# Log-space gated recurrent layer followed by a GRU layer with residuals

A Trainium2 kernel in raw Bass, and a series of changes to it. Each change is traced through the code, then its result is given.

The first layer runs in 32 half chunks: TensorE multiplies operands split into a high and a low part, ScalarE applies the gate functions, and VectorE scans along time. Its output goes to a DRAM scratch tensor in 16 chunks of batch rows and comes back in chunks of 8 time steps. The second layer is a GRU over 128 steps, and the input projections of later chunks are made in between. Chunks 4 to 14 use seven block products, four of them on sums held in `TA` and `TB`; the other chunks use plain products. Every engine has its own instruction stream, and semaphore counts order the engines' accesses to the shared SBUF and PSUM buffers.

## The inputs

The reference program's inputs, by name, type and shape:

~~~text
x: float32 [64, 128, 512]
cond_1024: float32 [64, 512]
L0_cond_W_f: float32 [512, 512]
L0_cond_b_f: float32 [512]
L0_cond_W_i: float32 [512, 512]
L0_cond_b_i: float32 [512]
L0_cond_W_h: float32 [512, 512]
L0_cond_b_h: float32 [512]
L1_cond_W_z: float32 [512, 512]
L1_cond_U_z: float32 [512, 512]
L1_cond_C_z: float32 [512, 512]
L1_cond_b_z: float32 [512]
L1_cond_W_r: float32 [512, 512]
L1_cond_U_r: float32 [512, 512]
L1_cond_C_r: float32 [512, 512]
L1_cond_b_r: float32 [512]
L1_cond_W: float32 [512, 512]
L1_cond_U: float32 [512, 512]
L1_cond_C: float32 [512, 512]
L1_cond_b: float32 [512]
~~~

## The kernel

This version passes the check below. Parts that the changes do not touch are left out, as marked.

~~~python
from contextlib import ExitStack
import concourse.bass as bass
from concourse import mybir
F32 = mybir.dt.float32
F32R = mybir.dt.float32r
F16 = mybir.dt.float16
BF16 = mybir.dt.bfloat16
I32 = mybir.dt.int32
ALU = mybir.AluOpType
ACT = mybir.ActivationFunctionType
AX = mybir.AxisListType
P = 128
KT = 4
B = 64
T = 128
NCH = 16
BC = B // NCH
TC = T // NCH
NQ = 2 * NCH
EPS = 1e-8
HS = 2.0 ** 14
EXPONENT = 0x7F800000
FLOOR = 2.0 ** -90
FLOOR1 = 2.0 ** -40
WIDE = 3
EARLY = NCH - 2
LOOK = 4
LAST_LOOK = 9
PARTS = TC // 2
WARM = 14
JOINT = 2 * TC
QUICK = 4
TURNS = 7
SUMS = (6, 10, 14)
LAST = (3, 6, 7)
PRODUCTS = ((0, 0), (1, 0), (0, 1))
def build(nc, x, cond, w1, b1, w2, u2, c2, b2, out):
    ctx = ExitStack()
    with ctx:
        def sb(name, n, dt=F32):
            return ctx.enter_context(nc.sbuf_tensor(name, [P, n], dt))
        def sem(name):
            return ctx.enter_context(nc.semaphore(name))
        x1d = nc.dram_tensor("x1_scratch", [P, KT, NCH, BC * T], F32, kind="Internal").ap()
        w_at = -(-nc.sbuf_base // 32) * 32
        W = sb("W", 3 * 2 * KT * 512, F32R)[:, :].rearrange("p (g h k n) -> p g h k n", g=3, h=2, k=KT)
        WF = W.bitcast(F32)
        xs_at = -(-nc.sbuf_base // 32) * 32
        XS = sb("XS", 2 * 2 * KT * 512, F32R)[:, :].rearrange("p (s h k n) -> p s h k n", s=2, h=2, k=KT)
        XF = XS.bitcast(F32)
        wh_at = -(-nc.sbuf_base // 32) * 32
        WH1 = sb("WH1", 3 * 2 * KT * 512, F16)[:, :].rearrange("p (g h k n) -> p g h k n", g=3, h=2, k=KT)
        def over(name, offset, n, dt=F32):
            return nc.alloc_sbuf_tensor_at(name, [P, n], dt, offset=offset)[:, :]
        raw01 = sb("raw01", 2 * 2048)
        AR = sb("AR", 16768)
        stage = [AR[:, 12288:14336], AR[:, 14336:16384]]
        raw = [stage[0], raw01[:, 0:2048], raw01[:, 2048:4096], over("raw3", xs_at + 8192, 2048)]
        HB = [over("HB0", xs_at, 2048), over("HB1", xs_at + 8192, 2048)]
        XH = [over(f"XH{i}", xs_at + 16384 + 8192 * i, 4096, F16).rearrange("p (h k n) -> p h k n", h=2, k=KT) for i in range(2)]
# ... lines 61 to 65 left out
        MK = AR[:, 11264:11776]
        W2 = over("W2", w_at, 12288, F16).rearrange("p (i h k n) -> p i h k n", i=3, h=2, k=KT)
        U = over("U", w_at + 24576, 12288, F16).rearrange("p (g h k n) -> p g h k n", g=3, h=2, k=KT)
        CW = over("CW", w_at + 24576, 6144).rearrange("p (g k n) -> p g k n", g=3, k=KT)
        XB = [a.rearrange("p (h k n) -> p h k n", h=2, k=KT) for a in (stage[1].bitcast(F16), over("XB1", xs_at + 16384, 4096, F16))]
        XP = [a.rearrange("p (g e n) -> p g e n", g=3, e=KT) for a in (over("XP0", wh_at, 6144), AR[:, 0:6144])]
        YL = AR[:, 6144:8192].rearrange("p (t e b) -> p t e b", t=TC, e=KT)
        Lb = sb("Lb", 8 * 129)[:, :]
        Ls = Lb.rearrange("p (s t) -> p s t", t=129)
        LT = AR[:, 11776:12288].rearrange("p (c j r t) -> p c j r t", c=2, j=2, t=TC)
        SW = [a.rearrange("p (h k n) -> p h k n", h=2, k=KT)
              for a in (over("SW0", xs_at, 4096, F16), AR[:, 8192:10240].bitcast(F16), AR[:, 10240:12288].bitcast(F16))]
        sw_from = [AR[:, 6144:8192], over("SWfrom", xs_at + 24576, 2048), AR[:, 6144:8192]]
        XT = [a.rearrange("p (h m k n) -> p h m k n", h=2, m=3, k=2)
              for a in (over("XT0", xs_at + 24576, 3072, F16), AR[:, 6144:7680].bitcast(F16))]
        Y1, Y2 = over("Y1", xs_at + 24576 + 6144, 512), AR[:, 7680:8192]
        TA, TB = (Lb[:, i * 512:(i + 1) * 512].rearrange("p (k n) -> p k n", k=2) for i in range(2))
        DV = AR[:, 16384:16768].rearrange("p (g e b) -> p g e b", g=3, e=2)
        CT = sb("CT", KT * B)[:, :].rearrange("p (k b) -> p k b", k=KT)
        B1 = sb("B1", 12)[:, :].rearrange("p (g e) -> p g e", g=3)
        B2 = sb("B2", 12)[:, :].rearrange("p (g e) -> p g e", g=3)
        V = sb("V", 12 * B)[:, :].rearrange("p (g e b) -> p g e b", g=3, e=KT)
# ... lines 88 to 91 left out
        ST = sb("ST", 10 * KT * B)
# ... lines 93 to 96 left out
        HL, RL = (sb(n, 2 * KT * B, F16)[:, :].rearrange("p (e s b) -> p e s b", e=KT, s=2) for n in ("HL", "RL"))
        hhi, hlo, rhi, rlo = HL[:, :, 0], HL[:, :, 1], RL[:, :, 0], RL[:, :, 1]
        ps = [ctx.enter_context(nc.psum_tensor(f"ps{i}", [P, 512], F32)) for i in range(8)]
        W1F, W1I, W1H, UZ, UR, UH, CR, CZ, WR, WZ, CH, WH = range(12)
        staged = [*w1, *u2, c2[1], c2[0], w2[1], w2[0], c2[2], w2[2]]
        STAGE = {W1F: 0, W1I: 1, WR: 0, WZ: 1, WH: 0, UZ: 1, UR: 0, UH: 1}
        SPLIT = (WR, WZ, WH, UZ, UR, UH)
        W1_SPLIT = (W1H, W1F, W1I)
        X1, W1S, REST, XS0 = 6, 7, 10, 11
        def stage_at(n):
            return x1c[1] if n == W1H else stage[STAGE[n]]
        def stage_k(n):
            return stage_at(n).rearrange("p (k n) -> p k n", k=KT)
        def x_landed(c):
            return d_x[c % 3], 16 * (c // 3 + (c % 3 > 0))
        DIRECT = (0, 1, 2, NCH - 3, NCH - 1)
        def directs(q):
            return sum(p // 2 in DIRECT for p in range(q + 1))
        def sums_added(c):
            return 16 * sum(b not in DIRECT and b % 2 == c % 2 for b in range(c + 1))
        def x1_whole(c):
            if c == NCH - 1:
                return s_x1, directs(NQ - 1)
            return (d_add[c % 2], 16 * (c // 2 + 1)) if c in DIRECT else (d_sum[c % 2], sums_added(c))
        def by_k(a):
            return a.rearrange("p (k n) -> p k n", k=KT)
        def half256(a, half):
            return a[:, :, half * 256:(half + 1) * 256]
        W1_ORDER = [(g, half) for half in range(2) for g in range(3)]
        C_ORDER = (1, 2, 0)
        C_STAGE = {1: CR, 2: CH, 0: CZ}
        C_PAIR = {2 * WIDE + 2: 1, 2 * WIDE + 3: 2, 2 * WIDE + 4: 0}
        W2_ORDER = (1, 0, 2)
        B_ORDER = (0, 2, 1)
        def split_place(r):
            return W2[:, r] if r < 3 else U[:, SPLIT[r] - UZ]
        def split_turn(q):
            r, s = divmod(q - 2 * WIDE, 4)
            return (r, s) if 0 <= r < 6 else (None, None)
        def scaled_turn(q):
            r, s = split_turn(q)
            c = (q + 3) // 2
            return ([W1S + 2, W1S] if q == 1 else [W1S + 1] if q == 2 else []) + ([r] if s == 1 else []) \
                + ([XS0 + c] if q % 2 and WIDE <= c < NCH else []) + ([X1] if q == NQ - 4 else [])
        SCALED = [i for q in range(NQ) for i in scaled_turn(q)]
        def scaled(i):
            return SCALED.index(i) + 1
        def scale(i):
            return slice(i, i + 1)
# ... lines 146 to 186 left out
        def pair_order(q):
            if q == 0:
                return ((0, 0), (0, 1), (1, 0), (1, 1), (2, 0), (2, 1))
            return ((0, 0), (1, 0), (0, 1), (1, 1), (2, 0), (2, 1))
# ... lines 191 to 197 left out
        def bank(*group):
            return place[group] % 8
        def emptied(i):
            kind, n = groups[i]
            if kind == "v":
                return s_v, C_ORDER.index(n) + 1
            if kind in ("a", "b"):
                return (s_xpa, n + 1) if kind == "a" else (s_xpb, KT * (n + 1))
            return (s_ni if kind == 2 else s_sig[kind]), n + 1
        def wait_bank(e, *group):
            if place[group] >= 8:
                e.wait_ge(*emptied(place[group] - 8))
        def slot(n):
            return slice((n % 2) * 512, (n % 2 + 1) * 512)
        def segments(n):
            return range(4 * (n % 2), 4 * (n % 2) + 4)
        R, C, Z, PB = (0, 1), (2, 3), 4, (5, 6, 7)
        def by_seven(j):
            return QUICK <= j < NCH - 1
# ... lines 217 to 220 left out
        def turn(j, g, m):
            return turns.index((j, g, m))
        def products_of(i):
            return 3 * KT * (KT if turns[i][0] == NCH - 1 else 1)
        def of_seven(i, *ms):
            return 0 <= i < len(turns) and by_seven(turns[i][0]) and turns[i][2] in ms
        def turns_of(j):
            return [i for i in range(len(turns)) if turns[i][0] == j]
        def by_act(i):
            return of_seven(i, 0, 4)
# ... lines 231 to 234 left out
        def preloads(i, m):
            return sum(of_seven(n, m) for n in range(i + 1))
        def bank_ready(i):
            if of_seven(i, 1):
                return s_prev, preloads(i, 1)
            if of_seven(i, 3):
                return s_predv, preloads(i, 3)
            return (s_xa, xa_count[i - 3]) if by_act(i - 3) else (s_xp, xp_count[i - 3])
# ... lines 243 to 250 left out
        def look(t):
            j = t // TC
            return LAST_LOOK if j >= NCH - 2 else 2 * LOOK if by_seven(j + 1) else LOOK
        def complete(items):
            return [i for i, n in items if n == products_of(i) - 1]
        def done_first(t):
            return complete(fills_of_step(t)[:look(t)]) if t >= 0 else []
        def done_second(t):
            return complete(fills_of_step(t)[look(t):]) if t >= 0 else []
        def xp_ready(t, g):
            j, tt = divmod(t, TC)
            if j < NCH - 1:
                return xp_count[turn(j, g, TURNS - 1 if by_seven(j) else KT - 1)]
            return xp_count[turn(j, g, tt // 2)] - (1 - tt % 2)
        def halves_of(j):
            return sum(TURNS if by_seven(c) else KT for c in range(1, j + 1))
        BLOCKS = (1, 0, 3, 4, 5, 2, 6)
        SUM_ORDER = (3, 0, 6, 2)
        def summed(j, m):
            return 4 * (j - QUICK) + SUM_ORDER.index(m) + 1
        def is_joint(t, g):
            return t < JOINT and g == 0
        CE = EARLY * BC
        def x1_rows(j, e, a, b):
            return x1d[:, e, a:b].rearrange("p c (b j t) -> p (c b) j t", j=NCH, t=TC)[:, :, j]
        def raw_rows(j, e, a, b):
            return raw[j % 4].rearrange("p (e n t) -> p e n t", e=KT, t=TC)[:, e, a * BC:b * BC]
        def by_step(a, n):
            return a.rearrange("p (n t) -> p t n", n=n)
        def chunks(j):
            return slice(0, CE * TC if j < 2 else 512)
        def x1_split(j, h, e):
            v, y = raw[j % 4][:, e * 512:(e + 1) * 512], XB[j % 2][:, h, e]
            if j < NCH - 1:
                return v[:, chunks(j)], y[:, chunks(j)]
            return by_step(v, B), y.rearrange("p (t n) -> p t n", t=TC)
        def blocks_of(j, m):
            y, z = XB[j % 2].rearrange("p h k (u n) -> p h k u n", u=2), XT[j % 2]
            return {0: (TB, z[:, :, 0]), 1: (x1_block(j, 0, 0), y[:, :, 0:2, 0]), 2: (TB, y[:, :, 0:2, 1]), 3: (TA, z[:, :, 1]),
                    4: (x1_block(j, 1, 0), y[:, :, 2:4, 0]), 5: (x1_block(j, 1, 1), y[:, :, 2:4, 1]), 6: (TA, z[:, :, 2])}[m]
        def x1_block(j, kk, half):
            return raw[j % 4].rearrange("p (k n t) -> p k n t", k=KT, t=TC)[:, 2 * kk:2 * kk + 2, :, 4 * half:4 * half + 4]
        def by_4(a):
            return a.rearrange("p (n t) -> p n t", t=TC // 2)
        def by_k4(a):
            return a.rearrange("p k (n t) -> p k n t", t=TC // 2)
        def by_e(a):
            return a.rearrange("p (e n) -> p e n", e=2)
        def xp_block(j, g, ee, half):
            return XP[j % 2][:, g, 2 * ee:2 * ee + 2].rearrange("p e (u n) -> p e u n", u=2)[:, :, half]
        LATE = [(j, c) for j in range(2) for c in (EARLY, EARLY + 1)]
        def late_src(j, c):
            return LT[:, c % 2, j].rearrange("p (e b) t -> p e (b t)", e=KT)
        def late_dst(h, j, c):
            return XB[j][:, h, :, c * 32:(c + 1) * 32]
        def two(a, h):
            return a[:, 2 * h:2 * h + 2]
# ... lines 308 to 310 left out
            def load_w1(i):
                g, half = W1_ORDER[i]
                sp.dma_start(half256(stage_k(g), half), half256(by_k(staged[g]), half)).then_inc(d_w1[i], 16)
            def load_stage(n):
                sp.dma_start(stage_at(n), staged[n]).then_inc(d_stage[n], 16)
# ... lines 316 to 326 left out
            def load_early(j, a, b):
                for e in range(KT):
                    sp.dma_start(raw_rows(j, e, a, b), x1_rows(j, e, a, b)).then_inc(d_early[j], 16)
            def store_x1(c):
                sp.wait_ge(*x1_whole(c))
                sp.dma_start(x1d[:, :, c, :], x1c[c % 2].rearrange("p (e n) -> p e n", e=KT)).then_inc(d_x1d[c % 2], 16)
# ... lines 333 to 364 left out
            def load_x1(j):
                sp.dma_start(raw[j % 4].rearrange("p (m t) -> p m t", t=TC),
                             x1d.rearrange("p e c (b j t) -> p (e c b) j t", j=NCH, t=TC)[:, :, j]).then_inc(d_x1r[j % 4], 16)
            load_x1(2)
            load_x1(3)
            def load_sw(i):
                sp.dma_start(sw_from[i], staged[(WR, WZ, WH)[i]]).then_inc(d_sw[i], 16)
# ... lines 372 to 395 left out
        def _(act):
            def w1_hi(i):
                g, half = W1_ORDER[i]
                act.wait_ge(d_w1[i], 16)
                act.activation(half256(W[:, g, 0], half), half256(stage_k(g), half), ACT.Copy).then_inc(s_w1hi, 1)
            w1_hi(0)
            for i, k in enumerate((0, 2)):
                act.wait_ge(d_x0[i], 16)
                act.activation(XS[:, 0, 0, k:k + 2], by_k(xbuf[0])[:, k:k + 2], ACT.Copy).then_inc(s_x0hi, 1)
            for i in range(1, 6):
                w1_hi(i)
            def x_hi(c):
# ... lines 408 to 410 left out
                if c < WIDE:
                    act.activation(XS[:, c % 2, 0], by_k(xbuf[c % 3]), ACT.Copy).then_inc(s_xhi, 1)
                    return
                act.wait_ge(s_up, scaled(XS0 + c))
                act.activation(XH[c % 2][:, 0], by_k(xbuf[c % 3]), ACT.Copy, scale=up[:, scale(XS0 + c)]).then_inc(s_xhi, 1)
            def w1_magnitudes(g):
                act.activation(WH1[:, g, 0], stage_k(g), ACT.Abs, accum_out=mx[:, scale(W1S + g)]).then_inc(s_maxw, 1)
            def w1x_hi(i):
                g = W1_SPLIT[i]
                act.wait_ge(s_up, scaled(W1S + g))
                act.activation(WH1[:, g, 0], stage_k(g), ACT.Copy, scale=up[:, scale(W1S + g)]).then_inc(s_w1xhi, 1)
            def magnitudes(r):
                act.wait_ge(d_stage[SPLIT[r]], 16)
                if r >= 3:
                    act.wait_ge(s_cmm, 3)
                act.activation(split_place(r)[:, 0], stage_k(SPLIT[r]), ACT.Abs, accum_out=mx[:, scale(r)]).then_inc(s_maxw, 1)
            def split_hi(r, half):
                k = slice(2 * half, 2 * half + 2)
                act.wait_ge(s_up, scaled(r))
                act.activation(split_place(r)[:, 0, k], stage_k(SPLIT[r])[:, k], ACT.Copy, scale=up[:, scale(r)]).then_inc(s_shi, 1)
            def early_hi():
                act.wait_ge(d_early[0], 2 * 16 * KT)
                act.wait_ge(s_slo, 12)
                act.wait_ge(s_up, scaled(X1))
                for e in range(KT):
                    v, high = x1_split(0, 0, e)
                    act.activation(high, v, ACT.Copy, scale=up[:, scale(X1)]).then_inc(s_ehi, 1)
            def x1_hi(j, i):
                if i == 0:
# ... lines 440 to 446 left out
                if by_seven(j):
                    m = BLOCKS[i]
                    if m in SUM_ORDER:
                        act.wait_ge(s_xs, summed(j, m))
                    v, halves = blocks_of(j, m)
                    if m in SUM_ORDER:
                        act.activation(halves[:, 0], v, ACT.Copy, scale=up[:, scale(X1)]).then_inc(s_x1hi, 1)
                        return
                    for k in range(2):
# ... lines 456 to 458 left out
                v, high = x1_split(j, 0, i)
                act.activation(high, v, ACT.Copy, scale=up[:, scale(X1)]).then_inc(s_x1hi, 1)
            def sw_hi(i, k):
                act.wait_ge(s_sws, 4 * (i + 1))
                act.activation(SW[i][:, 0, k], by_k(sw_from[i])[:, k], ACT.Copy, scale=up[:, scale(i)]).then_inc(s_swhi, 1)
            def put(i, v, done):
                g = turns[i][1]
                gi = W2_ORDER.index(g)
                act.activation(by_4(ps[PB[i % 3]][:, :]),
                               v.rearrange("p e b -> p (e b)").unsqueeze(2).to_broadcast([P, 2 * B, TC // 2]), ACT.Copy, scale=ux1[:, gi:gi + 1]).then_inc(done, 1)
            def put_v(i):
                act.wait_ge(s_ux1, 1)
                act.wait_ge(s_xp, xp_count[i - 3])
                put(i, V[:, turns[i][1], 0:2], s_prev)
            def take(i):
                j, g, m = turns[i]
                gi = W2_ORDER.index(g)
                act.wait_ge(s_prj, i + 1)
                if m == 4:
                    act.activation(xp_block(j, g, 0, 0), by_e(ps[PB[i % 3]][:, :]), ACT.Copy, scale=dx1[:, gi:gi + 1]).then_inc(s_xa, 1)
                    return
                if of_seven(i - 1, 6):
                    act.wait_ge(s_xp, xp_count[i - 1])
                act.wait_ge(s_dv, 1)
                act.wait_ge(s_dx1, 1)
                act.activation(Y1, ps[PB[i % 3]][:, :], ACT.Copy, scale=dx1[:, gi:gi + 1]).then_inc(s_xa, 1)
                act.wait_ge(s_xa, xa_count[i])
                put(i + 3, DV[:, g], s_predv)
            def sigmoids(q):
                F, I = Fb[q % 2], Ib[q % 2]
                for n in (2 * q, 2 * q + 1):
                    e = n % KT
                    if n == 0:
                        act.wait_ge(d_b1, 16)
                    c = q // 2
                    back = [dx[:, c, g:g + 1] if c >= WIDE else 1.0 for g in range(2)]
                    if c >= WIDE:
                        act.wait_ge(s_dx, c - WIDE + 1)
# ... lines 497 to 506 left out
            def logs(q):
                F, G = Fb[q % 2], Gb[q % 2]
                act.wait_ge(s_fe, q + 1)
                act.activation(F, F, ACT.Ln).then_inc(s_lnf, 1)
                act.activation(G, G, ACT.Ln).then_inc(s_lng, 1)
            def exps(q):
                G = Gb[q % 2]
# ... lines 514 to 564 left out
            act.preload_act_table_set("sigmoid_and_others")
            act.wait_ge(s_up, scaled(X1))
            for c in (EARLY, EARLY + 1):
                act.wait_ge(*x1_whole(c))
                v = x1c[c % 2].rearrange("p (r j t) -> p j r t", j=NCH, t=TC)[:, 0:2]
                act.activation(LT[:, c % 2], v, ACT.Copy).then_inc(s_late, 1)
            for j, c in LATE:
                act.wait_ge(s_late, c - EARLY + 1)
                if j == 1:
                    act.wait_ge(s_mm[2], 4 * (NCH - 1))
                act.activation(late_dst(0, j, c), late_src(j, c), ACT.Copy, scale=up[:, scale(X1)]).then_inc(s_lasthi, 1)
            for e in range(KT):
                x1_hi(1, e)
            for t in range(T):
                j, tt = divmod(t, TC)
                u = t - 1
                if t == 0:
                    act.wait_ge(s_xpa, 12)
                    act.wait_ge(s_xpb, KT * (B_ORDER.index(0) + 1))
                    act.activation(zg, XP[0][:, 0, :, 0:B], ACT.Sigmoid).then_inc(s_z, 1)
                    act.wait_ge(s_xpb, KT * (B_ORDER.index(2) + 1))
                    for h in range(2):
                        act.activation(two(hg, h), two(XP[0][:, 2, :, 0:B], h), ACT.Tanh).then_inc(s_hh, 1)
                    act.wait_ge(s_t1, 2)
                else:
# ... lines 590 to 608 left out
                if t >= 2:
                    act.wait_ge(s_y, t - 1)
                act.activation(hn[t % 2], Hst[t % 2], ACT.Copy, scale=1.0 / HS).then_inc(s_hn, 1)
                for i in done_second(t):
                    if by_act(i):
# ... lines 614 to 623 left out
        def _(dve):
            dve.memset(HL, 0.0).then_inc(s_hzero, 1)
            def w1_lo(i):
                g, half = W1_ORDER[i]
                dve.wait_ge(s_w1hi, i + 1)
                dve.tensor_tensor(half256(W[:, g, 1], half), half256(stage_k(g), half), half256(WF[:, g, 0], half),
                                  ALU.subtract).then_inc(s_w1lo, 1)
# ... lines 631 to 637 left out
            def w1h_largest():
                dve.tensor_reduce(mx[:, scale(W1S + 2)], stage_at(W1H), AX.X, ALU.max, apply_absolute_value=True).then_inc(s_maxh, 1)
            def x_largest(c):
                if c:
                    dve.wait_ge(*x_landed(c))
                dve.tensor_reduce(mx[:, scale(XS0 + c)], xbuf[c % 3], AX.X, ALU.max, apply_absolute_value=True).then_inc(s_maxx, 1)
            def rest_largest():
                dve.wait_ge(d_b1, 16)
                dve.wait_ge(d_cond, 16)
                dve.tensor_reduce(bound[:, 0:1], B1[:, 2], AX.X, ALU.max, apply_absolute_value=True).then_inc(s_rest, 1)
                dve.tensor_reduce(bound[:, 1:2], CT.rearrange("p k b -> p (k b)"), AX.X, ALU.max,
                                  apply_absolute_value=True).then_inc(s_rest, 1)
                dve.wait_ge(s_rest, 2)
                dve.tensor_tensor(mx[:, scale(REST)], bound[:, 0:1], bound[:, 1:2], ALU.add).then_inc(s_rest, 1)
            w1h_largest()
            x_largest(0)
            def gates(q):
                F, I, G = Fb[q % 2], Ib[q % 2], Gb[q % 2]
                dve.wait_ge(s_sig[0], 2 * q + 2)
                dve.wait_ge(s_sig[1], 2 * q + 2)
                if q >= 2:
                    dve.wait_ge(*((s_x1, directs(q - 2)) if (q - 2) // 2 in DIRECT else (s_s, q - 1)))
                dve.scalar_tensor_tensor(out=G, in0=F, scalar=EPS, in1=I, op0=ALU.add, op1=ALU.add).then_inc(s_gs, 1)
                dve.wait_ge(s_gs, q + 1)
                dve.scalar_tensor_tensor(out=F, in0=G, scalar=EPS, in1=F, op0=ALU.mult, op1=ALU.add).then_inc(s_fe, 1)
            def candidate(n):
                i, e = Ib[n // 2 % 2][:, slot(n)], n % KT
# ... lines 665 to 670 left out
                dve.scalar_tensor_tensor(out=i, in0=ps[bank(2, n)][:, :], scalar=(B1[:, 2] if c < WIDE else bx[:, c])[:, e:e + 1],
                                         in1=i, op0=ALU.add, op1=ALU.mult).then_inc(s_ni, 1)
            def scan_logs(q):
                F, G = Fb[q % 2], Gb[q % 2]
# ... lines 675 to 682 left out
                dve.wait_ge(s_scanl, q + 1)
                dve.tensor_tensor(g8, Ls[:, :, 0:T], g8, ALU.add).then_inc(s_arg, 1)
            def hidden(q):
                I, G = Ib[q % 2], Gb[q % 2]
# ... lines 687 to 701 left out
                for n in (2 * q, 2 * q + 1):
                    if c in DIRECT:
                        dve.tensor_tensor_scan(G[:, slot(n)], MK, I[:, slot(n)], 0.0, ALU.mult, ALU.add).then_inc(s_scanh, 1)
                        continue
                    y = HB[c % 2][:, h * 1024:(h + 1) * 1024]
                    dve.tensor_tensor_scan(y[:, slot(n)], MK, I[:, slot(n)], 0.0, ALU.mult, ALU.add).then_inc(s_scanh, 1)
            def finish(q):
                c, h = divmod(q, 2)
                g = Gb[q % 2]
                dve.wait_ge(s_scanh, 2 * q + 2)
                if c == NCH - 1:
                    dve.wait_ge(*x_landed(c))
                    dve.tensor_tensor(g, g, xbuf[c % 3][:, h * 1024:(h + 1) * 1024], ALU.add).then_inc(s_px, 1)
                    dve.wait_ge(s_px, h + 1)
                dve.wait_ge(s_h0, q + 1)
                o = x1c[c % 2][:, h * 1024:(h + 1) * 1024]
                dve.tensor_tensor(o, o, g, ALU.add).then_inc(s_x1, 1)
            def x_lo(c):
                dve.wait_ge(s_xhi, c)
                if c < WIDE:
                    dve.tensor_tensor(XS[:, c % 2, 1], by_k(xbuf[c % 3]), XF[:, c % 2, 0], ALU.subtract).then_inc(s_xlo, 1)
                else:
                    dve.scalar_tensor_tensor(out=XH[c % 2][:, 1], in0=by_k(xbuf[c % 3]), scalar=up[:, scale(XS0 + c)],
                                             in1=XH[c % 2][:, 0], op0=ALU.mult, op1=ALU.subtract).then_inc(s_xlo, 1)
            def exponent(i):
                c, n = scale(i), scaled(i)
# ... lines 728 to 743 left out
                dve.wait_ge(s_inv, n)
                dve.tensor_scalar(up[:, c], er[:, c], 2.0 / least, 2.0 ** 13 / room, ALU.min, ALU.mult).then_inc(s_up, 1)
                if i >= XS0:
                    dve.wait_ge(s_dn, n)
                    dve.tensor_scalar(dx[:, i - XS0], dn[:, W1S:W1S + 3], dn[:, c], None, ALU.mult).then_inc(s_dx, 1)
                    dve.wait_ge(s_up, n)
                    dve.tensor_scalar(bx[:, i - XS0], B1[:, 2], up[:, scale(W1S + 2)], up[:, c], ALU.mult, ALU.mult).then_inc(s_bx, 1)
                if i == X1:
                    dve.wait_ge(s_dn, n)
                    dve.tensor_scalar(dx1[:, :], dn[:, 0:3], dn[:, c], None, ALU.mult).then_inc(s_dx1, 1)
                    dve.wait_ge(s_up, n)
                    dve.tensor_scalar(ux1[:, :], up[:, 0:3], up[:, c], None, ALU.mult).then_inc(s_ux1, 1)
            def x1_bound():
                dve.wait_ge(s_allx, NCH)
                dve.tensor_reduce(bound[:, 2:3], ag[:, XS0:XS0 + NCH], AX.X, ALU.max).then_inc(s_bound, 1)
                dve.tensor_scalar(bound[:, 3:4], ag[:, scale(W1S + 2)], 2.0 * KT * P, 2.0, ALU.mult, ALU.add).then_inc(s_bound, 1)
                dve.wait_ge(s_restall, 1)
                dve.tensor_scalar(bound[:, 0:1], ag[:, scale(REST)], 2.0, None, ALU.mult).then_inc(s_bound, 1)
                dve.wait_ge(s_bound, 3)
                dve.tensor_tensor(bound[:, 1:2], bound[:, 2:3], bound[:, 3:4], ALU.mult).then_inc(s_bound, 1)
                dve.wait_ge(s_bound, 4)
                dve.tensor_tensor(ag[:, scale(X1)], bound[:, 1:2], bound[:, 0:1], ALU.add).then_inc(s_bound, 1)
            def w1x_lo(i):
                g = W1_SPLIT[i]
                dve.wait_ge(s_w1xhi, i + 1)
                dve.scalar_tensor_tensor(out=WH1[:, g, 1], in0=stage_k(g), scalar=up[:, scale(W1S + g)], in1=WH1[:, g, 0],
                                         op0=ALU.mult, op1=ALU.subtract).then_inc(s_w1xlo, 1)
            def split_lo(r, half):
                k = slice(2 * half, 2 * half + 2)
                dve.wait_ge(s_shi, 2 * r + half + 1)
                dve.scalar_tensor_tensor(out=split_place(r)[:, 1, k], in0=stage_k(SPLIT[r])[:, k], scalar=up[:, scale(r)],
                                         in1=split_place(r)[:, 0, k], op0=ALU.mult, op1=ALU.subtract).then_inc(s_slo, 1)
            def early_lo():
                for e in range(KT):
                    dve.wait_ge(s_ehi, e + 1)
                    (v, high), (_, low) = x1_split(0, 0, e), x1_split(0, 1, e)
                    dve.scalar_tensor_tensor(out=low, in0=v, scalar=up[:, scale(X1)], in1=high,
                                             op0=ALU.mult, op1=ALU.subtract).then_inc(s_elo, 1)
            def x1_lo(j, i):
                dve.wait_ge(s_x1hi, halves_of(j - 1) + i + 1)
                if by_seven(j):
                    v, halves = blocks_of(j, BLOCKS[i])
                    high, low = halves[:, 0], halves[:, 1]
                    if BLOCKS[i] not in SUM_ORDER:
                        for k in range(2):
                            op = dve.scalar_tensor_tensor(out=by_4(low[:, k]), in0=v[:, k], scalar=up[:, scale(X1)],
                                                          in1=by_4(high[:, k]), op0=ALU.mult, op1=ALU.subtract)
                        op.then_inc(s_x1lo, 1)
                        return
                else:
                    (v, high), (_, low) = x1_split(j, 0, i), x1_split(j, 1, i)
                dve.scalar_tensor_tensor(out=low, in0=v, scalar=up[:, scale(X1)], in1=high,
                                         op0=ALU.mult, op1=ALU.subtract).then_inc(s_x1lo, 1)
            def x1_sum(j, m):
                n = summed(j, m)
                dve.wait_ge(s_x1lo, halves_of(j - 1) + {3: 0, 0: 0, 6: BLOCKS.index(3) + 1, 2: BLOCKS.index(0) + 1}[m])
                if m == 3:
                    dve.wait_ge(d_x1r[j % 4], 16 * ((j + 2) // 4))
                else:
                    dve.wait_ge(s_xs, n - 1)
                o, a, b, op = {3: (TA, x1_block(j, 1, 1), x1_block(j, 0, 1), ALU.subtract),
                               0: (TB, by_k4(TA), x1_block(j, 0, 0), ALU.add),
                               6: (TA, x1_block(j, 1, 0), by_k4(TB), ALU.subtract),
                               2: (TB, x1_block(j, 0, 1), x1_block(j, 0, 0), ALU.subtract)}[m]
                for k in range(2):
                    last = dve.tensor_tensor(by_4(o[:, k]), a[:, k], b[:, k], op)
                last.then_inc(s_xs, 1)
            def sw_sums(i, part):
                a11, a21, a12, a22 = (by_k(sw_from[i])[:, 2 * k:2 * k + 2, 256 * e:256 * e + 256] for k in range(2) for e in range(2))
                if part == 0:
                    dve.wait_ge(d_sw[i], 16)
                    dve.tensor_tensor(a22, a21, a22, ALU.add).then_inc(s_sws, 1)
                    dve.wait_ge(s_sws, 4 * i + 1)
                    dve.tensor_tensor(a21, a11, a21, ALU.subtract).then_inc(s_sws, 1)
                else:
                    dve.wait_ge(s_sws, 4 * i + 2)
                    dve.tensor_tensor(a11, a22, a11, ALU.subtract).then_inc(s_sws, 1)
                    dve.wait_ge(s_sws, 4 * i + 3)
                    dve.tensor_tensor(a12, a12, a11, ALU.subtract).then_inc(s_sws, 1)
            def sw_lo(i, k):
                dve.wait_ge(s_swhi, KT * i + k + 1)
                dve.scalar_tensor_tensor(out=SW[i][:, 1, k], in0=by_k(sw_from[i])[:, k], scalar=up[:, scale(i)],
                                         in1=SW[i][:, 0, k], op0=ALU.mult, op1=ALU.subtract).then_inc(s_swlo, 1)
            def add_b2(g):
                if g == C_ORDER[0]:
                    dve.wait_ge(d_b2, 16)
                dve.wait_ge(s_cmm, C_ORDER.index(g) + 1)
                for e in range(KT):
                    op = dve.tensor_scalar(V[:, g, e], ps[bank("v", g)][:, e * B:(e + 1) * B], B2[:, g, e:e + 1], None, ALU.add)
# ... lines 833 to 865 left out
            def evacuate_a(n):
# ... lines 867 to 871 left out
                dve.scalar_tensor_tensor(out=XP[0][:, g, e].rearrange("p (t n) -> p t n", t=TC)[:, :, 0:CE],
                                         in0=by_step(ps[bank("a", n)][:, 0:CE * TC], CE), scalar=dx1[:, n // KT:n // KT + 1],
                                         in1=V[:, g, e, 0:CE].unsqueeze(1).to_broadcast([P, TC, CE]),
                                         op0=ALU.mult, op1=ALU.add).then_inc(s_xpa, 1)
            def evacuate_b(n):
                g, e = B_ORDER[n // KT], n % KT
                gi = W2_ORDER.index(g)
                dve.wait_ge(s_pb, n // KT + 1)
                dve.scalar_tensor_tensor(out=XP[0][:, g, e].rearrange("p (t n) -> p t n", t=TC)[:, :, CE:],
                                         in0=by_step(ps[bank("b", n // KT)][:, e * 64:(e + 1) * 64], B - CE),
                                         scalar=dx1[:, gi:gi + 1],
                                         in1=V[:, g, e, CE:].unsqueeze(1).to_broadcast([P, TC, B - CE]),
                                         op0=ALU.mult, op1=ALU.add).then_inc(s_xpb, 1)
            for n in range(4):
                evacuate_a(n)
# ... lines 887 to 890 left out
            def late_lo(i):
                j, c = LATE[i]
                dve.wait_ge(s_lasthi, i + 1)
                dve.scalar_tensor_tensor(out=late_dst(1, j, c), in0=late_src(j, c), scalar=up[:, scale(X1)],
                                         in1=late_dst(0, j, c), op0=ALU.mult, op1=ALU.subtract).then_inc(s_lastlo, 1)
            late_lo(0)
            late_lo(1)
# ... lines 898 to 910 left out
            def evacuate(i, step=None):
# ... lines 912 to 925 left out
                elif m == 1:
                    dve.wait_ge(s_xa, xa_count[i])
                    out, src, v = Y1, p, Y1
                elif m == 2:
# ... lines 930 to 935 left out
                dve.scalar_tensor_tensor(out=out, in0=src, scalar=dx1[:, gi:gi + 1], in1=v,
                                         op0=ALU.mult, op1=ALU.add).then_inc(s_xp, 1)
            def in_parts(i):
                return turns[i][0] == NCH - 1
            def evacuate_first(t):
                for i in [n for n in done_second(t - 1) if in_parts(n)] + done_first(t):
                    if not by_act(i):
                        evacuate(i, 0)
            def evacuate_second(t):
                for i in done_second(t - 1) + done_first(t):
                    if in_parts(i):
                        evacuate(i, 1)
                for i in done_second(t):
                    if not in_parts(i) and not by_act(i):
                        evacuate(i)
            def add_x(t, dst, b, g, es, s_high, s_done, count):
                j, tt = divmod(t, TC)
                joint = is_joint(t, g)
                w = 2 * B if joint else B
                src = ps[b][:, 0:len(es) * w].rearrange("p (e b) -> p e b", e=len(es))
                xx = XP[j % 2][:, g, es[0]:es[-1] + 1]
                if by_seven(j):
                    xx = xx.rearrange("p e (u n t) -> p e u n t", u=2, t=TC // 2)[:, :, tt // 4, :, tt % 4]
                else:
                    xx = xx[:, :, tt * B:(tt + 1) * B]
                o = dst[:, es[0]:es[-1] + 1]
                if j == 0:
                    dve.wait_ge(s_xpa, KT * (W2_ORDER.index(g) + 1))
                    dve.wait_ge(s_xpb, KT * (B_ORDER.index(g) + 1))
                else:
                    dve.wait_ge(s_xp, xp_ready(t, g))
                    if by_seven(j):
                        dve.wait_ge(s_xa, xa_count[turn(j, g, 4)])
                op = dve.scalar_tensor_tensor(out=o, in0=src[:, :, 0:B], scalar=dn[:, scale(3 + g)], in1=xx,
                                              op0=ALU.mult, op1=ALU.add)
                if joint:
                    op.then_inc(s_high, 1)
                    dve.wait_ge(s_high, count)
                    op = dve.scalar_tensor_tensor(out=o, in0=src[:, :, B:], scalar=dn[:, scale(3 + g)], in1=o,
                                                  op0=ALU.mult, op1=ALU.add)
                op.then_inc(s_done, 1)
            for t in range(T):
                j, tt = divmod(t, TC)
                Hp, Hn = Hst[(t + 1) % 2], Hst[t % 2]
                u = t - 1
                if t == 0:
# ... lines 982 to 989 left out
                    dve.wait_ge(s_hhi, 2)
                    dve.tensor_tensor(hlo, Hn, hhi, ALU.subtract).then_inc(s_hlo, 1)
                    evacuate_first(t)
                    evacuate_second(t)
                    continue
                for h in range(2):
                    dve.wait_ge(s_R, 2 * u + h + 1)
                    add_x(t, rg, R[h], 1, (2 * h, 2 * h + 1), s_rh, s_pr, 2 * u + h + 1)
                for h in range(2):
                    dve.wait_ge(s_r, 2 * u + h + 1)
                    dve.tensor_tensor(two(rhi, h), two(rg, h), two(Hp, h), ALU.mult).then_inc(s_rhi, 1)
                dve.tensor_tensor(rf, rg, Hp, ALU.mult).then_inc(s_rf, 1)
                dve.wait_ge(s_rhi, 2 * u + 2)
                dve.wait_ge(s_rf, u + 1)
                dve.tensor_tensor(rlo, rf, rhi, ALU.subtract).then_inc(s_rlo, 1)
                dve.wait_ge(s_Z, u + 1)
                add_x(t, zg, Z, 0, (0, 1, 2, 3), s_zh, s_pz, u + 1)
                evacuate_first(t)
                for h in range(2):
                    dve.wait_ge(s_C, 2 * u + h + 1)
                    add_x(t, hg, C[h], 2, (2 * h, 2 * h + 1), s_ch, s_pc, 2 * u + h + 1)
                for h in range(2):
                    dve.wait_ge(s_hh, 2 * t + h + 1)
                    if h == 0:
                        dve.wait_ge(s_z, t + 1)
                    dve.scalar_tensor_tensor(out=two(t1, h), in0=two(hg, h), scalar=HS, in1=two(zg, h),
                                             op0=ALU.mult, op1=ALU.mult).then_inc(s_t1, 1)
                if t < T - 1:
                    for h in range(2):
                        dve.wait_ge(s_t1, 2 * t + h + 1)
                        if h == 0:
                            dve.wait_ge(s_zch, u + 1)
                        dve.tensor_tensor(two(hhi, h), two(t1, h), two(zc, h), ALU.add).then_inc(s_hhi, 1)
                else:
                    dve.wait_ge(s_t1, 2 * t + 2)
                    dve.wait_ge(s_zch, u + 1)
                if t >= 2:
                    dve.wait_ge(s_hn, t - 1)
                dve.tensor_tensor(Hn, t1, zc, ALU.add).then_inc(s_H, 1)
                if t < T - 1:
                    dve.wait_ge(s_hhi, 2 * t + 2)
                    dve.wait_ge(s_H, u + 1)
                    dve.tensor_tensor(hlo, Hn, hhi, ALU.subtract).then_inc(s_hlo, 1)
                evacuate_second(t)
                if by_seven(j + 2):
                    if tt == 4:
                        x1_sum(j + 2, 6)
                    if tt:
                        x1_lo(j + 2, tt - 1)
                    for m in {0: (3, 0), 4: (2,)}.get(tt, ()):
                        x1_sum(j + 2, m)
                elif 3 <= tt < 7 and j + 2 < NCH:
                    x1_lo(j + 2, tt - 3)
                if t == 2:
                    dve.tensor_tensor(DV, V[:, :, 2:4], V[:, :, 0:2], ALU.subtract).then_inc(s_dv, 1)
                for i in range(3):
                    if 0 <= t - SUMS[i] < 2:
                        sw_sums(i, t - SUMS[i])
                    if 3 <= t - SUMS[i] < 3 + KT:
                        sw_lo(i, t - SUMS[i] - 3)
            dve.wait_ge(s_hn, T)
            dve.wait_ge(s_y, T - 1)
            dve.tensor_tensor(YL[:, TC - 1],
                              raw[(NCH - 1) % 4].rearrange("p (e n t) -> p t e n", e=KT, t=TC)[:, TC - 1],
                              hn[(T - 1) % 2], ALU.add).then_inc(s_y, 1)
        @block.tensor
        def _(pe):
            zeros = HL.rearrange("p e s b -> p (e s b)")
# ... lines 1058 to 1071 left out
            for q in range(NQ):
# ... lines 1073 to 1075 left out
                for i, (g, a) in enumerate(pair_order(q)):
# ... lines 1077 to 1079 left out
                    for n in range(12):
                        (wp, xp), k = PRODUCTS[n // KT], n % KT
                        if c == WIDE and a == 0 and h == 0:
                            if n == 0:
                                pe.wait_ge(s_w1xhi, W1_SPLIT.index(g) + 1)
                            if n == KT:
                                pe.wait_ge(s_w1xlo, W1_SPLIT.index(g) + 1)
                        if c == 0 and a == 0:
                            if n == 0:
# ... lines 1089 to 1101 left out
                    op.then_inc(s_mm[g], 1)
            def second_weights(gi, wp, k, e):
                return W2[:, gi, wp, k, e * P:(e + 1) * P]
            for i in range(12):
# ... lines 1106 to 1133 left out
            def ready(j, g, m, i, n):
# ... lines 1135 to 1146 left out
                if n == 2 * KT:
                    pe.wait_ge(s_x1lo, count)
                    if j == 1:
                        pe.wait_ge(s_lastlo, 4)
            def seven(i, n):
# ... lines 1152 to 1154 left out
                if n == 0 and m == 0 and j == QUICK:
                    pe.wait_ge(s_swlo, KT * (gi + 1))
                w = SW[gi] if m in (0, 2, 3, 5) else W2[:, gi]
                kk, ee = {0: (0, 0), 1: (0, 0), 2: (1, 1), 3: (0, 1), 4: (1, 0), 5: (1, 0), 6: (1, 1)}[m]
# ... lines 1159 to 1163 left out
            def project(i, n):
                j, g, m = turns[i]
                if n == 0:
                    if i < 3:
                        pe.wait_ge(*emptied(max(m for m in range(len(groups)) if m % 8 == PB[i])))
                    else:
                        pe.wait_ge(*bank_ready(i))
# ... lines 1171 to 1245 left out
            def largest(i, found, done):
                pool.wait_ge(*found)
                pool.partition_all_reduce(ag[:, scale(i)], mx[:, scale(i)], P, bass.bass_isa.ReduceOp.max).then_inc(done, 1)
# ... lines 1249 to 1290 left out
def kernel(**inputs):
# ... lines 1292 to 1310 left out
    aps = {n: nc.dram_tensor(f"in_{n}", list(v.shape), F32, kind="ExternalInput").ap() for n, v in arrays.items()}
    out = nc.dram_tensor("out_y", [NCH, P, 2048], F32, kind="ExternalOutput").ap()
# ... lines 1313 to 1321 left out
~~~

## The check

Each version is built for the chip and then run in the instruction-level simulator with its race detector on. The run must end, and the outputs must be finite and agree with the reference within bounds. A version can fail by a data race (a PSUM bank conflict among them), a semaphore race, a deadlock, NaN or inf, wrong values, a read of memory that it has not written, or a refusal by the build. The simulator fills memory that was never written with NaN and refuses most reads of bytes that still belong to an earlier tile.

## Change 1, to the kernel above

~~~diff
--- before.py
+++ after.py
@@ -796,7 +796,6 @@
                                          op0=ALU.mult, op1=ALU.subtract).then_inc(s_x1lo, 1)
             def x1_sum(j, m):
                 n = summed(j, m)
-                dve.wait_ge(s_x1lo, halves_of(j - 1) + {3: 0, 0: 0, 6: BLOCKS.index(3) + 1, 2: BLOCKS.index(0) + 1}[m])
                 if m == 3:
                     dve.wait_ge(d_x1r[j % 4], 16 * ((j + 2) // 4))
                 else:
@@ -1032,11 +1031,9 @@
                     dve.tensor_tensor(hlo, Hn, hhi, ALU.subtract).then_inc(s_hlo, 1)
                 evacuate_second(t)
                 if by_seven(j + 2):
-                    if tt == 4:
-                        x1_sum(j + 2, 6)
                     if tt:
                         x1_lo(j + 2, tt - 1)
-                    for m in {0: (3, 0), 4: (2,)}.get(tt, ()):
+                    for m in {0: (3, 0), 3: (6,), 4: (2,)}.get(tt, ()):
                         x1_sum(j + 2, m)
                 elif 3 <= tt < 7 and j + 2 < NCH:
                     x1_lo(j + 2, tt - 3)
~~~

The change removes the `s_x1lo` wait from `x1_sum` and moves the sum for `m` 6 from the start of `tt` 4 to after `x1_lo` in `tt` 3. Two things are to be checked: whether `x1_hi` and `x1_lo` have read `TA` and `TB` before each overwrite, and whether the sums still reach `s_xs` in the order that `summed` assumes.

`x1_lo(j + 2, 2)` splits block 3, whose `v` is `TA`. It waits for `s_x1hi`, so ScalarE's read of `TA` is over, and then its own instruction reads `TA`. In `tt` 3 the next call is now `x1_sum(j + 2, 6)`, whose output is `TA`. For chunk 4 `summed` gives `n` 3, and the one wait left is `dve.wait_ge(s_xs, n - 1)`, for 2. Both increments come from the sums of `tt` 0. VectorE no longer awaits the `s_x1lo` increment of the split queued just before. The Trainium skill's page "VectorE: DVE Perf Modes" says that the gap behind an instruction is no data fence and that an instruction which is not held starts earlier. Queue order alone therefore does not place the read of `TA` before the write.

The sums are issued as 3 and 0 in `tt` 0, 6 in `tt` 3 and 2 in `tt` 4, which is `SUM_ORDER`, so `s_xs` keeps its meaning. `TB` is read by block 0 in `tt` 2 and rewritten behind the waits of `tt` 4. The overwrite of `TA` in `tt` 3 is a data race.

Verdict: it fails with a data race.

Result: the version failed with a data race.

~~~text
RaceCondition: Single-core race (core 0)
WRITE(Lb) without proper synchronization with prior op READ(Lb) which is DVE instruction #1130, but this WRITE is only synchronized with DVE instructions through #1126.
Prior Instruction I-6443 : DVE TensorScalarPtr wait:S[x1hi]>=15 out=[dt.float16@XT0_61_set+2048:[[3072, 128], [1, 512]]] in=[dt.float32@Lb_set:[[1032, 128], [1, 512]], dt.float32@up_set+6:[[27, 128], [1, 1]], dt.float16@XT0_61_set+512:[[3072, 128], [1, 512]]] op0=AluOpType.mult reverse0=False op1=AluOpType.subtract reverse1=False apply_transpose=False is_tensor_scalar_addr=False is_scalar_tensor_tensor=True is_tensor_tensor_scan=False negate_second_output=False  update:S[x1lo]++1
[cut]
~~~

## Change 2, to the kernel above

~~~diff
--- before.py
+++ after.py
@@ -475,7 +475,7 @@
                 gi = W2_ORDER.index(g)
                 act.wait_ge(s_prj, i + 1)
                 if m == 4:
-                    act.activation(xp_block(j, g, 0, 0), by_e(ps[PB[i % 3]][:, :]), ACT.Copy, scale=dx1[:, gi:gi + 1]).then_inc(s_xa, 1)
+                    act.activation(xp_block(j, g, 0, 0), by_4(ps[PB[i % 3]][:, :]), ACT.Copy, scale=dx1[:, gi:gi + 1]).then_inc(s_xa, 1)
                     return
                 if of_seven(i - 1, 6):
                     act.wait_ge(s_xp, xp_count[i - 1])
~~~

The change views the PSUM bank that `take` reads for `m` 4 through `by_4` instead of `by_e`, with the output `xp_block(j, g, 0, 0)` unchanged. Two things are to be checked: whether the input and output of this `activation` have shapes that the instruction accepts together, and whether each bank column still lands at the element of `XP` that `add_x` reads for it.

`by_e` views the 512 columns of the bank as 2 by 256, and `by_4` views them as 128 by 4. Both walk columns 0 to 511 in ascending order. The output `xp_block(j, g, 0, 0)` is two runs of 256, also 512 elements, and its own pattern is unchanged. Each operand of an engine instruction carries its own start, steps and counts, and `dx1[:, gi:gi + 1]` is one value per partition, so the element counts agree and column i still goes to output element i.

Column 256e + c therefore lands at offset c of half 0 in row e of `XP`. `x1_lo` pairs `by_4(low[:, k])` with a block of n and t, so c is 4n + t. `add_x` cuts the 512 columns into `u` 2, `n` 64 and `t` 4 and takes `[:, :, tt // 4, :, tt % 4]`, which for `tt` 0 to 3 is offset 4n + `tt` of half 0, the same element. The increment of `s_xa` is kept, so `dve.wait_ge(s_xa, xa_count[turn(j, g, 4)])` still orders this read after the copy.

Verdict: it passes the check.

Result: the version passed the check.

## Change 3, to the kernel above

~~~diff
--- before.py
+++ after.py
@@ -953,11 +953,7 @@
                 joint = is_joint(t, g)
                 w = 2 * B if joint else B
                 src = ps[b][:, 0:len(es) * w].rearrange("p (e b) -> p e b", e=len(es))
-                xx = XP[j % 2][:, g, es[0]:es[-1] + 1]
-                if by_seven(j):
-                    xx = xx.rearrange("p e (u n t) -> p e u n t", u=2, t=TC // 2)[:, :, tt // 4, :, tt % 4]
-                else:
-                    xx = xx[:, :, tt * B:(tt + 1) * B]
+                xx = XP[j % 2][:, g, es[0]:es[-1] + 1, tt * B:(tt + 1) * B]
                 o = dst[:, es[0]:es[-1] + 1]
                 if j == 0:
                     dve.wait_ge(s_xpa, KT * (W2_ORDER.index(g) + 1))
@@ -1032,11 +1028,9 @@
                     dve.tensor_tensor(hlo, Hn, hhi, ALU.subtract).then_inc(s_hlo, 1)
                 evacuate_second(t)
                 if by_seven(j + 2):
-                    if tt == 4:
-                        x1_sum(j + 2, 6)
                     if tt:
                         x1_lo(j + 2, tt - 1)
-                    for m in {0: (3, 0), 4: (2,)}.get(tt, ()):
+                    for m in {0: (3, 0), 3: (6,), 4: (2,)}.get(tt, ()):
                         x1_sum(j + 2, m)
                 elif 3 <= tt < 7 and j + 2 < NCH:
                     x1_lo(j + 2, tt - 3)
~~~

The change makes `add_x` read `XP` by the slice `tt * B:(tt + 1) * B` for every chunk, and moves the `m` 6 call of `x1_sum` to after `x1_lo` in `tt` 3. Two things are to be checked: whether that slice holds step `tt` in `by_seven` chunks, and whether the `s_x1lo` wait in `x1_sum` can be met at its new place.

In chunks 4 to 14 `take` copies the bank of `m` 4 into an `xp_block`, which is one half of four steps. `x1_lo` lays a block's columns out through `by_4(low[:, k])`, so column 4n + t holds batch row n at step t of its half. Step `tt` thus lies at offset 256(`tt` // 4) + 4n + `tt` % 4, a stride of 4 over 64 rows. The new slice takes 64 adjacent columns. For `tt` 1 these are 64 to 127, which hold rows 16 to 31 at steps 0 to 3, where columns 1, 5, up to 253 are needed. Batch row 0 gets the projection of row 16 at step 0. The waits of `add_x` are untouched, so the data is present and finite, but in each step 63 of the 64 rows get that of another row or step.

The moved `x1_sum` waits for `halves_of(j - 1)` plus 3 on `s_x1lo`, 15 for chunk 4. The third `x1_lo` of the chunk is queued just before it and raises exactly that count, so the wait is met. The sums keep the order 3, 0, 6, 2. The gates of steps 32 to 119 are formed from misplaced projections, and the outputs are wrong.

Verdict: it gives wrong values.

Result: the version gave wrong values.

~~~text
output 0 (64, 128, 512): relative error 2.538e-01 (under 2e-2 is asked for); farthest at (19, 88, 52): -2.8631820678710938 for -1.3134509325027466
~~~
